# A change to a kernel

A Trainium2 kernel in raw Bass. Each change is traced through the code before it is run; then its result is given, and at the end why.

## The inputs

From the reference program:

~~~python
kernel_name = 'mk_cond_seq_d1_seqx_r8_c1e380'
~~~

The reference program's inputs, by name, type and shape:

~~~text
x: float32 [32, 32, 256]
pos_BxS: int32 [32, 32]
cond_2048: float32 [32, 256]
L0_cond_ln1_w: float32 [256]
L0_cond_ln1_tw: float32 [256, 256]
L0_cond_ln2_w: float32 [256]
L0_cond_ln2_tw: float32 [256, 256]
L0_cond_Wq: float32 [256, 256]
L0_cond_Wk: float32 [32, 256]
L0_cond_Wv: float32 [32, 256]
L0_cond_Wo: float32 [256, 256]
L0_cond_Wg: float32 [1024, 256]
L0_cond_Wu: float32 [1024, 256]
L0_cond_Wd: float32 [256, 1024]
~~~

## The kernel

This version passes the check below.

~~~python
from contextlib import ExitStack
import numpy as np
import concourse.bass as bass
from concourse import mybir
F32 = mybir.dt.float32
F32R = mybir.dt.float32r
I32 = mybir.dt.int32
ALU = mybir.AluOpType
ACT = mybir.ActivationFunctionType
AX = mybir.AxisListType
P = 128
BATCH, SEQ, HIDDEN = 32, 32, 256
HEADS, HD, INTER = 8, 32, 1024
TOKENS = BATCH * SEQ
HALF = HD // 2
KH = HIDDEN // P
QK = (HEADS + 1) * HD
QKV = QK + HD
BPT = P // SEQ
TILES = TOKENS // P
CT = 2
GROUPS = TILES // CT
GT = CT * P
GB = CT * BPT
HG = HEADS // BPT
CHUNKS = INTER // P
VB = BPT * HD
GU = 2 * KH * P
EPS = 1e-6
ROPE_BASE = 10000.0
RING = 3
A_COND, A_TW1 = 0, KH * BATCH
A_COLS = A_TW1 + KH * HIDDEN
S_LN1, S_LN2 = 0, KH
S_MASK = S_LN2 + KH
S_FREQ = S_MASK + BPT
S_COLS = S_FREQ + HALF
B_ID, B_TW2 = 0, P
B_WO = B_TW2 + KH * HIDDEN
B_COLS = B_WO + HG * HIDDEN
TURN = 2 * np.pi
TURN_1 = 6.28125
TURN_2 = float(np.float32(TURN - TURN_1))
ROUNDER = 1.5 * 2**23
PI_32 = 3.1415925
def block_program(nc, xT, x_tok, pos, pack_s, pack_a, w_qkv, pack_b, w_gu, w_d, out):
    with ExitStack() as ctx:
        def sb(name, shape, dt=F32):
            return ctx.enter_context(nc.sbuf_tensor(name, shape, dt))
        def sem(name):
            return ctx.enter_context(nc.semaphore(name))
        xt = sb("xt", [P, GROUPS, KH, GT])
        xk = sb("xk", [P, TILES, HIDDEN])
        pos_sb = sb("pos_sb", [P, TILES], I32)
        small = sb("small", [P, S_COLS])
        pa = sb("pa", [P, A_COLS])
        pb = sb("pb", [P, B_COLS])
        wqkv = sb("wqkv", [P, KH, QKV])
        wgu = sb("wgu", [P, CHUNKS, GU])
        wd = sb("wd", [P, CHUNKS, HIDDEN])
        cond = pa[:, A_COND:A_TW1].rearrange("p (k b) -> p k b", k=KH)
        tw1 = pa[:, A_TW1:A_COLS].rearrange("p (k n) -> p k n", k=KH)
        ln = [small[:, S_LN1:S_LN2], small[:, S_LN2:S_MASK]]
        mask = small[:, S_MASK:S_FREQ]
        freq = small[:, S_FREQ:S_COLS]
        ident = pb[:, B_ID:B_TW2]
        tw2 = pb[:, B_TW2:B_WO].rearrange("p (k n) -> p k n", k=KH)
        wo = pb[:, B_WO:B_COLS].rearrange("p (j n) -> p j n", j=HG)
        wqkv_h, wqkv_l = sb("wqkv_h", [P, KH, QKV], F32R), sb("wqkv_l", [P, KH, QKV], F32R)
        wgu_h, wgu_l = sb("wgu_h", [P, CHUNKS, GU], F32R), sb("wgu_l", [P, CHUNKS, GU], F32R)
        wd_h, wd_l = sb("wd_h", [P, CHUNKS, HIDDEN], F32R), sb("wd_l", [P, CHUNKS, HIDDEN], F32R)
        ang = sb("ang", [P, TILES, HALF])
        turns = sb("turns", [P, TILES, HALF])
        redu = [sb(f"redu{n}", [P, TILES, HALF]) for n in range(3)]
        sin_in = sb("sin_in", [P, TILES, HALF])
        cos_in = sb("cos_in", [P, TILES, HALF])
        cos = sb("cos", [P, TILES, HALF])
        sin = sb("sin", [P, 2, TILES, HALF])
        mod = [sb(f"mod{n}", [P, KH, BATCH]) for n in range(2)]
        half_neg = sb("half_neg", [P, CT])
        hx = sb("hx", [P, GROUPS, KH, GT])
        hx_h, hx_l = sb("hx_h", [P, GROUPS, KH, GT], F32R), sb("hx_l", [P, GROUPS, KH, GT], F32R)
        qkv_sb = sb("qkv_sb", [P, TILES, QKV])
        sq1, sq2 = sb("sq1", [P, CT, HIDDEN]), sb("sq2", [P, CT, HIDDEN])
        ss1, ms1, rstd1 = (sb(n, [P, CT]) for n in ("ss1", "ms1", "rstd1"))
        cos_r = sb("cos_r", [P, CT, 2, HALF])
        sin_r = sb("sin_r", [P, 2, CT, HALF])
        mask_r = sb("mask_r", [P, CT, BPT])
        rot_a = sb("rot_a", [P, CT, QK])
        rot_b = sb("rot_b", [P, CT, QK])
        qk_rot = sb("qk_rot", [P, CT, QK])
        qkT = sb("qkT", [P, CT, QK])
        kbd = sb("kbd", [P, CT, BPT, SEQ])
        vbd = sb("vbd", [P, CT, VB + BPT])
        top = sb("top", [P, CT * HG * BPT])
        below = sb("below", [P, CT * HG * P])
        prob = sb("prob", [P, CT * HG * P])
        probT = sb("probT", [P, CT * HG * P])
        inv = sb("inv", [P, CT * HG, BPT])
        ctxn = sb("ctxn", [P, CT * HG * P])
        ctxT = sb("ctxT", [P, CT * HG, P])
        ss2, ms2, rstd2 = (sb(n, [P, CT]) for n in ("ss2", "ms2", "rstd2"))
        xn = sb("xn", [P, CT, HIDDEN])
        h2 = sb("h2", [P, KH, GT])
        h2_h = sb("h2_h", [P, KH, GT], F32R)
        h2_l = sb("h2_l", [P, KH, GT], F32R)
        th = sb("th", [P, RING, GT])
        sg = sb("sg", [P, RING, GT])
        hf = sb("hf", [P, CHUNKS, GT])
        hf_h, hf_l = sb("hf_h", [P, CHUNKS, GT], F32R), sb("hf_l", [P, CHUNKS, GT], F32R)
        ps_a = ctx.enter_context(nc.psum_tensor("ps_a", [P, CT, 512], F32))
        ps_s = ctx.enter_context(nc.psum_tensor("ps_s", [P, 512], F32))
        ps_t = ctx.enter_context(nc.psum_tensor("ps_t", [P, 512], F32))
        ps_gu = ctx.enter_context(nc.psum_tensor("ps_gu", [P, RING, 2, GT], F32))
        ps_d = ctx.enter_context(nc.psum_tensor("ps_d", [P, CT, HIDDEN], F32))
        ctx_ps = ps_a[:, :, :].rearrange("p c (j n) -> p (c j) n", j=HG)
        in_small, in_pos, in_pa, in_wqkv, in_pb = (sem(n) for n in ("in_small", "in_pos", "in_pa", "in_wqkv", "in_pb"))
        in_xt = [sem(f"in_xt{n}") for n in range(3)]
        in_xk = [sem(f"in_xk{n}") for n in range(2)]
        in_wgu = [sem(f"in_wgu{n}") for n in range(4)]
        in_wd = [sem(f"in_wd{n}") for n in range(2)]
        out_done = sem("out_done")
        chain = sem("chain")
        half_ready = sem("half_ready")
        sin_ready = sem("sin_ready")
        mod_ps = sem("mod_ps")
        mod_ready = sem("mod_ready")
        ones_ready = sem("ones_ready")
        wqkv_hi, wqkv_lo = sem("wqkv_hi"), sem("wqkv_lo")
        wgu_hi, wgu_lo = sem("wgu_hi"), sem("wgu_lo")
        wd_hi, wd_lo = sem("wd_hi"), sem("wd_lo")
        hx_hi = sem("hx_hi")
        hx_ready = [sem(f"hx_ready{n}") for n in range(2)]
        hx_lo = [sem(f"hx_lo{n}") for n in range(2)]
        ss1_ready, ms1_ready, rstd1_ready = sem("ss1_ready"), sem("ms1_ready"), sem("rstd1_ready")
        tab_ready = sem("tab_ready")
        qkv_ready, qkv_copied = sem("qkv_ready"), sem("qkv_copied")
        rot_ready, qkv_used = sem("rot_ready"), sem("qkv_used")
        qk_ready, qkT_ready, kbd_ready, vbd_ready = sem("qk_ready"), sem("qkT_ready"), sem("kbd_ready"), sem("vbd_ready")
        scores_ready, top_ready, below_ready = sem("scores_ready"), sem("top_ready"), sem("below_ready")
        prob_ready, probT_ps, probT_ready = sem("prob_ready"), sem("probT_ps"), sem("probT_ready")
        ctx_ready, inv_ready, ctxn_ready, ctxT_ready = sem("ctx_ready"), sem("inv_ready"), sem("ctxn_ready"), sem("ctxT_ready")
        proj_ready, x2_ready = sem("proj_ready"), sem("x2_ready")
        ss2_ready, ms2_ready, rstd2_ready = sem("ss2_ready"), sem("ms2_ready"), sem("rstd2_ready")
        xn_ready, xnT_ps = sem("xn_ready"), sem("xnT_ps")
        h2_ready, h2_hi, h2_lo = sem("h2_ready"), sem("h2_hi"), sem("h2_lo")
        gu_ready, th_ready, sg_ready, hf_ready = sem("gu_ready"), sem("th_ready"), sem("sg_ready"), sem("hf_ready")
        hf_hi, hf_lo = sem("hf_hi"), sem("hf_lo")
        down_ready, final_ready = sem("down_ready"), sem("final_ready")
        out_v = out.rearrange("(t p) n -> p t n", p=P)
        block = ctx.enter_context(nc.Block())
        @block.sync
        def _(sp):
            sp.dma_start(pa[:, :], pack_a).then_inc(in_pa, 16)
            sp.dma_start(pos_sb[:, :], pos).then_inc(in_pos, 16)
            sp.dma_start(wqkv[:, :, :], w_qkv).then_inc(in_wqkv, 16)
            sp.dma_start(xk[:, 0:CT, :], x_tok[:, 0:CT]).then_inc(in_xk[0], 16)
            sp.dma_start(xt[:, 1], xT[:, 1]).then_inc(in_xt[1], 16)
            sp.dma_start(pb[:, :], pack_b).then_inc(in_pb, 16)
            sp.dma_start(xt[:, 2:GROUPS], xT[:, 2:GROUPS]).then_inc(in_xt[2], 16)
            sp.dma_start(wgu[:, 0:2, :], w_gu[:, 0:2]).then_inc(in_wgu[0], 16)
            sp.dma_start(wgu[:, 2:4, :], w_gu[:, 2:4]).then_inc(in_wgu[1], 16)
            sp.dma_start(xk[:, CT:TILES, :], x_tok[:, CT:TILES]).then_inc(in_xk[1], 16)
            for n in range(2, 4):
                sp.dma_start(wgu[:, 2 * n:2 * n + 2, :], w_gu[:, 2 * n:2 * n + 2]).then_inc(in_wgu[n], 16)
            for n in range(2):
                sp.dma_start(wd[:, 4 * n:4 * n + 4, :], w_d[:, 4 * n:4 * n + 4]).then_inc(in_wd[n], 16)
            for g in range(GROUPS - 1):
                sp.wait_ge(final_ready, g + 1)
                sp.dma_start(out_v[:, bass.ds(g * CT, CT), :], xk[:, bass.ds(g * CT, CT), :]).then_inc(out_done, 16)
            for c in range(CT):
                t = TILES - CT + c
                sp.wait_ge(final_ready, GROUPS + c)
                sp.dma_start(out_v[:, t, :], xk[:, t, :]).then_inc(out_done, 16)
            sp.wait_ge(out_done, 16 * (GROUPS - 1 + CT))
        def done(g, c, n):
            return g * CT + c + n
        def span(c, n, width):
            return slice(c * width, (c + n) * width)
        def bank_s(g, c, n):
            return ps_gu[:, 0].rearrange("p u t -> p (u t)") if (g, c) == (0, 1) else ps_s[:, :]
        def bank_t(g, c, n):
            return ps_gu[:, 1].rearrange("p u t -> p (u t)") if (g, c) == (0, 1) else ps_t[:, :]
        def bank_qkv(g, c):
            if g == 0:
                return ps_a[:, c, 0:QKV]
            return (ps_d[:, :, :].rearrange("p c n -> p (c n)"),
                    ps_gu[:, RING - 1].rearrange("p u t -> p (u t)"))[c][:, 0:QKV]
        def sums(g, c):
            return ps_s[:, 0:HIDDEN] if g == GROUPS - 1 and c == 1 else ps_d[:, c, :]
        def per_batch(m, g, c, n):
            return m[:, :, bass.ds(g * GB + c * BPT, n * BPT)].unsqueeze(3).broadcast_to([P, KH, n * BPT, SEQ])
        def by_batch(ap, c, n):
            return ap[:, :, span(c, n, P)].rearrange("p k (b s) -> p k b s", s=SEQ)
        def modulate_tiles(engine, g, c, n):
            return engine.tensor_tensor(by_batch(hx[:, g], c, n), by_batch(xt[:, g], c, n), per_batch(mod[0], g, c, n),
                                        ALU.mult)
        def low_tiles(engine, g, c, n):
            sl = span(c, n, P)
            return engine.tensor_tensor(hx_l[:, g, :, sl], hx[:, g, :, sl], hx_h[:, g, :, sl].bitcast(F32), ALU.subtract)
        def split_products(pe, ps, lhs_h, lhs_l, rhs_h, rhs_l, first, last):
            pe.matmul(ps, lhs_h, rhs_h, start=first, stop=False)
            pe.matmul(ps, lhs_h, rhs_l, start=False, stop=False)
            return pe.matmul(ps, lhs_l, rhs_h, start=False, stop=last)
        @block.tensor
        def _(pe):
            def norm_scale(n):
                w, loaded, bank = ((tw1, in_pa, ps_s), (tw2, in_pb, ps_t))[n]
                pe.wait_ge(loaded, 16)
                for f in range(KH):
                    for k in range(KH):
                        mm = pe.matmul(bank[:, span(f, 1, BATCH)], w[:, k, span(f, 1, P)], cond[:, k, :],
                                       start=(k == 0), stop=(k == KH - 1))
                mm.then_inc(mod_ps, 1)
            def qkv(g, c):
                if (g, c) == (1, 0):
                    pe.wait_ge(mod_ready, 2)
                if g > 1:
                    pe.wait_ge(qkv_copied, CT * (g - 2) + c + 1)
                n_lo, rest = (0, 0) if g == 0 else (1, CT)
                pe.wait_ge(hx_hi, done(g, c, 1))
                for step, (x, w) in enumerate(((hx_h, wqkv_h), (hx_l, wqkv_h), (hx_h, wqkv_l))):
                    if step == 1:
                        pe.wait_ge(hx_lo[n_lo], done(g, c, 1) - rest)
                    for k in range(KH):
                        if g == 0 and step == 0:
                            pe.wait_ge(wqkv_hi, k + 1)
                        if g == 0 and step == 2:
                            pe.wait_ge(wqkv_lo, k + 1)
                        mm = pe.matmul(bank_qkv(g, c), x[:, g, k, span(c, 1, P)], w[:, k, :],
                                       start=(step == 0 and k == 0), stop=(step == 2 and k == KH - 1))
                mm.then_inc(qkv_ready, 1)
            def scores(g, c0, n):
                if g == 0:
                    pe.wait_ge(mod_ready, 1)
                else:
                    pe.wait_ge(x2_ready, CT * g)
                pe.wait_ge(kbd_ready, done(g, c0, n))
                for c in range(c0, c0 + n):
                    for j in range(HG):
                        mm = pe.matmul(bank_s(g, c0, n)[:, span(c * HG + j, 1, P)], qkT[:, c, span(j, 1, P)],
                                       kbd[:, c].rearrange("p b t -> p (b t)"), start=True, stop=True)
                mm.then_inc(scores_ready, n)
            def turn_probs(g, c, n):
                pe.wait_ge(prob_ready, done(g, c, n))
                if g:
                    pe.wait_ge(h2_ready, CT * g)
                else:
                    pe.wait_ge(mod_ready, 2)
                for i in range(c * HG, (c + n) * HG):
                    mm = pe.transpose(bank_t(g, c, n)[:, span(i, 1, P)], prob[:, span(i, 1, P)], ident)
                mm.then_inc(probT_ps, n)
            def context(g, c, n):
                pe.wait_ge(probT_ready, done(g, c, n))
                pe.wait_ge(vbd_ready, done(g, c, n))
                pe.wait_ge(ones_ready, 1)
                if g:
                    pe.wait_ge(ctxn_ready, CT * g)
                else:
                    pe.wait_ge(rot_ready, done(g, c, n))
                for i in range(c * HG, (c + n) * HG):
                    mm = pe.matmul(ctx_ps[:, i, 0:VB + BPT], probT[:, span(i, 1, P)], vbd[:, i // HG, :],
                                   start=True, stop=True)
                mm.then_inc(ctx_ready, n)
            def project(g, c0, n):
                pe.wait_ge(ctxT_ready, done(g, c0, n))
                pe.wait_ge(below_ready, done(g, c0, n))
                for c in range(c0, c0 + n):
                    for j in range(HG):
                        mm = pe.matmul(bank_s(g, c0, n)[:, span(c, 1, HIDDEN)], ctxT[:, c * HG + j, :], wo[:, j, :],
                                       start=(j == 0), stop=(j == HG - 1))
                mm.then_inc(proj_ready, n)
            def turn_x(g, c0, n):
                pe.wait_ge(xn_ready, done(g, c0, n))
                pe.wait_ge(probT_ready, done(g, c0, n))
                for c in range(c0, c0 + n):
                    for k in range(KH):
                        mm = pe.transpose(bank_t(g, c0, n)[:, span(k * CT + c, 1, P)], xn[:, c, span(k, 1, P)], ident)
                mm.then_inc(xnT_ps, n)
            def gate_up(g, m):
                pe.wait_ge(h2_hi, CT * (g + 1))
                pe.wait_ge(h2_lo, CT * (g + 1))
                pe.wait_ge(wgu_hi, m // 2 + 1)
                pe.wait_ge(wgu_lo, m // 2 + 1)
                n = g * CHUNKS + m
                if n == RING - 1:
                    pe.wait_ge(qkv_copied, TILES - CT)
                if n >= RING:
                    pe.wait_ge(hf_ready, n - RING + 1)
                for part in range(2):
                    for k in range(KH):
                        w = slice((part * KH + k) * P, (part * KH + k + 1) * P)
                        mm = split_products(pe, ps_gu[:, n % RING, part, :], wgu_h[:, m, w], wgu_l[:, m, w],
                                            h2_h[:, k, :], h2_l[:, k, :], k == 0, k == KH - 1)
                mm.then_inc(gu_ready, 1)
            def down(g, c, m0, m1):
                if m0 == 0 and c == 0 and g:
                    pe.wait_ge(final_ready, g)
                for m in range(m0, m1):
                    pe.wait_ge(wd_hi, m // 4 + 1)
                    pe.wait_ge(wd_lo, m // 4 + 1)
                    pe.wait_ge(hf_hi, g * CHUNKS + m + 1)
                    pe.wait_ge(hf_lo, g * CHUNKS + m + 1)
                    sl = slice(c * P, (c + 1) * P)
                    mm = split_products(pe, sums(g, c), hf_h[:, m, sl], hf_l[:, m, sl], wd_h[:, m, :], wd_l[:, m, :],
                                        m == 0, m == CHUNKS - 1)
                if m1 == CHUNKS:
                    mm.then_inc(down_ready, 1)
            norm_scale(0)
            qkv(0, 0)
            qkv(0, 1)
            norm_scale(1)
            scores(0, 0, 1)
            qkv(1, 0)
            turn_probs(0, 0, 1)
            scores(0, 1, 1)
            qkv(1, 1)
            context(0, 0, 1)
            turn_probs(0, 1, 1)
            qkv(2, 0)
            context(0, 1, 1)
            project(0, 0, 1)
            qkv(2, 1)
            project(0, 1, 1)
            qkv(3, 0)
            turn_x(0, 0, 1)
            qkv(3, 1)
            turn_x(0, 1, 1)
            for g in range(GROUPS - 1):
                a = g + 1
                gate_up(g, 0)
                gate_up(g, 1)
                scores(a, 0, CT)
                for m in range(2, 5):
                    gate_up(g, m)
                turn_probs(a, 0, CT)
                gate_up(g, 5)
                context(a, 0, CT)
                gate_up(g, 6)
                down(g, 0, 0, 2)
                project(a, 0, CT)
                gate_up(g, 7)
                down(g, 0, 2, CHUNKS)
                turn_x(a, 0, CT)
                down(g, 1, 0, CHUNKS)
            g = GROUPS - 1
            for m in range(CHUNKS):
                gate_up(g, m)
            down(g, 0, 0, CHUNKS - 1)
            down(g, 1, 0, 2)
            down(g, 0, CHUNKS - 1, CHUNKS)
            down(g, 1, 2, CHUNKS)
        @block.vector
        def _(dve):
            steps = [0]
            def link(ins):
                steps[0] += 1
                ins.then_inc(chain, 1)
                dve.wait_ge(chain, steps[0])
            dve.memset(half_neg[:, :], -0.5).then_inc(half_ready, 1)
            def modulation(n):
                dve.wait_ge(mod_ps, n + 1)
                bank = (ps_s, ps_t)[n]
                for f in range(KH):
                    ins = dve.tensor_scalar(mod[n][:, f, :], bank[:, f * BATCH:(f + 1) * BATCH], 1.0, ln[n][:, f:f + 1],
                                            ALU.add, ALU.mult)
                ins.then_inc(mod_ready, 1)
                dve.wait_ge(mod_ready, n + 1)
            def modulate_x(c):
                dve.wait_ge(in_xt[0], 16)
                modulate_tiles(dve, 0, c, 1).then_inc(hx_ready[0], 1)
            def low_x(c):
                dve.wait_ge(hx_hi, c + 1)
                low_tiles(dve, 0, c, 1).then_inc(hx_lo[0], 1)
            def mean_square_1(g):
                dve.wait_ge(ss1_ready, CT * (g + 1))
                dve.tensor_scalar(ms1[:, :], ss1[:, :], 1.0 / HIDDEN, EPS, ALU.mult, ALU.add).then_inc(ms1_ready, 1)
            def angles():
                dve.wait_ge(in_pos, 16)
                dve.wait_ge(in_small, 16)
                link(dve.tensor_tensor(ang[:, :, :], pos_sb[:, :].unsqueeze(2).broadcast_to([P, TILES, HALF]),
                                       freq.unsqueeze(1).broadcast_to([P, TILES, HALF]), ALU.mult))
                link(dve.tensor_scalar(redu[2][:, :, :], ang[:, :, :], 1.0 / TURN, ROUNDER, ALU.mult, ALU.add))
                link(dve.tensor_scalar(turns[:, :, :], redu[2][:, :, :], -ROUNDER, None, ALU.add))
                link(dve.scalar_tensor_tensor(out=redu[0][:, :, :], in0=turns[:, :, :], scalar=-TURN_1,
                                              in1=ang[:, :, :], op0=ALU.mult, op1=ALU.add))
                link(dve.scalar_tensor_tensor(out=redu[1][:, :, :], in0=turns[:, :, :], scalar=-TURN_2,
                                              in1=redu[0][:, :, :], op0=ALU.mult, op1=ALU.add))
                link(dve.tensor_scalar(sin_in[:, :, :], redu[1][:, :, :], PI_32, -PI_32, ALU.min, ALU.max))
                link(dve.scalar_tensor_tensor(out=redu[0][:, :, :], in0=sin_in[:, :, :], scalar=-1.0,
                                              in1=sin_in[:, :, :], op0=ALU.mult, op1=ALU.min))
                link(dve.tensor_scalar(cos_in[:, :, :], redu[0][:, :, :], TURN / 4, None, ALU.add))
            def tables(g):
                if g == 0:
                    dve.wait_ge(sin_ready, 3)
                else:
                    dve.wait_ge(vbd_ready, CT * g)
                dve.wait_ge(rstd1_ready, g + 1)
                r = rstd1[:, :]
                dve.tensor_tensor(cos_r[:, :, :, :],
                                  cos[:, bass.ds(g * CT, CT), :].unsqueeze(2).broadcast_to([P, CT, 2, HALF]),
                                  r.unsqueeze(2).unsqueeze(3).broadcast_to([P, CT, 2, HALF]), ALU.mult)
                dve.tensor_tensor(sin_r[:, :, :, :], sin[:, :, bass.ds(g * CT, CT), :],
                                  r.unsqueeze(1).unsqueeze(3).broadcast_to([P, 2, CT, HALF]), ALU.mult)
                dve.tensor_tensor(mask_r[:, :, :], mask.unsqueeze(1).broadcast_to([P, CT, BPT]),
                                  r.unsqueeze(2).broadcast_to([P, CT, BPT]), ALU.mult).then_inc(tab_ready, 1)
            def raw(g, cs):
                return qkv_sb[:, g * CT + cs.start:g * CT + cs.stop, :] if g else ps_a[:, cs, :]
            def rotate_b(g, c, n):
                dve.wait_ge(tab_ready, g + 1)
                if g:
                    dve.wait_ge(qkv_copied, CT * g)
                else:
                    dve.wait_ge(qkv_ready, c + n)
                if g:
                    dve.wait_ge(qk_ready, CT * g)
                cs = slice(c, c + n)
                q = raw(g, cs)[:, :, 0:QK].rearrange("p c (h d) -> p c h d", d=HD)
                b = rot_b[:, cs, :].rearrange("p c (h d) -> p c h d", d=HD)
                for half in range(2):
                    to, frm = span(half, 1, HALF), span(1 - half, 1, HALF)
                    dve.tensor_tensor(b[:, :, :, to], q[:, :, :, frm],
                                      sin_r[:, half, cs].unsqueeze(2).broadcast_to([P, n, HEADS + 1, HALF]), ALU.mult)
            def rotate_a(g, c, n):
                cs = slice(c, c + n)
                q = raw(g, cs)[:, :, 0:QK].rearrange("p c (h d) -> p c h d", d=HD)
                a = rot_a[:, cs, :].rearrange("p c (h d) -> p c h d", d=HD)
                dve.tensor_tensor(a, q, cos_r[:, cs, :, :].rearrange("p c u d -> p c (u d)").unsqueeze(2)
                                  .broadcast_to([P, n, HEADS + 1, HD]), ALU.mult).then_inc(rot_ready, n)
            def add_rotation(g, c, n):
                cs = slice(c, c + n)
                dve.wait_ge(rot_ready, done(g, c, n))
                dve.tensor_tensor(qk_rot[:, cs, :], rot_a[:, cs, :], rot_b[:, cs, :], ALU.add).then_inc(qk_ready, n)
            def spread_v(g, c, n):
                if g:
                    dve.wait_ge(ctx_ready, CT * g)
                cs = slice(c, c + n)
                v = raw(g, cs)[:, :, QK:QKV].unsqueeze(2).broadcast_to([P, n, BPT, HD])
                dve.tensor_tensor(vbd[:, cs, 0:VB].rearrange("p c (b d) -> p c b d", b=BPT), v,
                                  mask_r[:, cs, :].unsqueeze(3).broadcast_to([P, n, BPT, HD]),
                                  ALU.mult).then_inc(vbd_ready, n)
            def turn_qk(g, c, n):
                dve.wait_ge(qk_ready, done(g, c, n))
                if g:
                    dve.wait_ge(scores_ready, CT * g)
                cs = slice(c, c + n)
                dve.transpose(qkT[:, cs, :].rearrange("p c n -> p (c n)"),
                              qk_rot[:, cs, :].rearrange("p c n -> p (c n)")).then_inc(qkT_ready, n)
            def spread_k(g, c, n):
                dve.wait_ge(qkT_ready, done(g, c, n))
                cs = slice(c, c + n)
                dve.tensor_tensor(kbd[:, cs, :, :],
                                  qkT[:, cs, HEADS * HD:QK].unsqueeze(2).broadcast_to([P, n, BPT, SEQ]),
                                  mask.unsqueeze(1).unsqueeze(3).broadcast_to([P, n, BPT, SEQ]),
                                  ALU.mult).then_inc(kbd_ready, n)
            def by_row(ap):
                return ap.rearrange("p (n t) -> p n t", t=SEQ)
            def take_max(g, c, n):
                dve.wait_ge(scores_ready, done(g, c, n))
                s = by_row(bank_s(g, c, n)[:, span(c, n, HG * P)])
                t = top[:, span(c, n, HG * BPT)]
                dve.tensor_reduce(t, s, AX.X, ALU.max).then_inc(top_ready, n)
            def take_below(g, c, n):
                rows = n * HG * BPT
                s = by_row(bank_s(g, c, n)[:, span(c, n, HG * P)])
                t = top[:, span(c, n, HG * BPT)]
                dve.wait_ge(top_ready, done(g, c, n))
                if g:
                    dve.wait_ge(prob_ready, CT * g)
                dve.tensor_tensor(by_row(below[:, span(c, n, HG * P)]), s, t.unsqueeze(2).broadcast_to([P, rows, SEQ]),
                                  ALU.subtract).then_inc(below_ready, n)
            def invert(g, c, n):
                ns = span(c, n, HG)
                dve.wait_ge(ctx_ready, done(g, c, n))
                dve.reciprocal(inv[:, ns, :], ctx_ps[:, ns, VB:VB + BPT]).then_inc(inv_ready, n)
            def normalise(g, c, n):
                ns = span(c, n, HG)
                dve.wait_ge(inv_ready, done(g, c, n))
                dve.tensor_tensor(ctxn[:, span(c, n, HG * P)].rearrange("p (n b d) -> p n b d", b=BPT, d=HD),
                                  ctx_ps[:, ns, 0:VB].rearrange("p n (b d) -> p n b d", d=HD),
                                  inv[:, ns, :].unsqueeze(3).broadcast_to([P, n * HG, BPT, HD]),
                                  ALU.mult).then_inc(ctxn_ready, n)
            def turn_ctx(g, c, n):
                dve.wait_ge(ctxn_ready, done(g, c, n))
                if g:
                    dve.wait_ge(proj_ready, CT * g)
                dve.transpose(ctxT[:, span(c, n, HG), :].rearrange("p n t -> p (n t)"),
                              ctxn[:, span(c, n, HG * P)]).then_inc(ctxT_ready, n)
            def add_attention(g, c, n):
                dve.wait_ge(proj_ready, done(g, c, n))
                dve.wait_ge(ss1_ready, CT * (g + 1))
                x = xk[:, bass.ds(g * CT + c, n), :].rearrange("p c n -> p (c n)")
                dve.tensor_tensor(x, bank_s(g, c, n)[:, span(c, n, HIDDEN)], x, ALU.add).then_inc(x2_ready, n)
            def mean_square_2(g, c, n):
                dve.wait_ge(ss2_ready, done(g, c, n))
                dve.tensor_scalar(ms2[:, c:c + n], ss2[:, c:c + n], 1.0 / HIDDEN, EPS,
                                  ALU.mult, ALU.add).then_inc(ms2_ready, n)
            def scale_x(g, c0, n):
                dve.wait_ge(rstd2_ready, done(g, c0, n))
                if g:
                    dve.wait_ge(xnT_ps, CT * g)
                for c in range(c0, c0 + n):
                    ins = dve.tensor_scalar(xn[:, c, :], xk[:, g * CT + c, :], rstd2[:, c:c + 1], None, ALU.mult)
                ins.then_inc(xn_ready, n)
            def modulate_x2(g, c, n):
                dve.wait_ge(xnT_ps, done(g, c, n))
                if g:
                    dve.wait_ge(h2_hi, CT * g)
                t = bank_t(g, c, n).rearrange("p (k n) -> p k n", k=KH)
                dve.tensor_tensor(by_batch(h2, c, n), by_batch(t, c, n), per_batch(mod[1], g, c, n),
                                  ALU.mult).then_inc(h2_ready, n)
            def low_x2(g, c, n):
                sl = span(c, n, P)
                dve.wait_ge(h2_hi, done(g, c, n))
                dve.tensor_tensor(h2_l[:, :, sl], h2[:, :, sl], h2_h[:, :, sl].bitcast(F32),
                                  ALU.subtract).then_inc(h2_lo, n)
            def gated(g, m):
                n = g * CHUNKS + m
                dve.wait_ge(th_ready, n + 1)
                if n >= RING:
                    dve.wait_ge(hf_ready, n - RING + 1)
                dve.scalar_tensor_tensor(out=sg[:, n % RING], in0=th[:, n % RING], scalar=1.0,
                                         in1=ps_gu[:, n % RING, 0, :], op0=ALU.add, op1=ALU.mult).then_inc(sg_ready, 1)
            def hidden(g, m):
                n = g * CHUNKS + m
                dve.wait_ge(sg_ready, n + 1)
                if g:
                    dve.wait_ge(hf_lo, n - CHUNKS + 1)
                dve.tensor_tensor(hf[:, m], sg[:, n % RING], ps_gu[:, n % RING, 1, :], ALU.mult).then_inc(hf_ready, 1)
            def finish(g):
                dve.wait_ge(down_ready, CT * (g + 1))
                x = xk[:, bass.ds(g * CT, CT), :]
                dve.scalar_tensor_tensor(out=x, in0=ps_d[:, :, :], scalar=0.5, in1=x,
                                         op0=ALU.mult, op1=ALU.add).then_inc(final_ready, 1)
            def finish_last(c):
                t = TILES - CT + c
                dve.wait_ge(down_ready, t + 1)
                dve.scalar_tensor_tensor(out=xk[:, t, :], in0=sums(GROUPS - 1, c), scalar=0.5, in1=xk[:, t, :],
                                         op0=ALU.mult, op1=ALU.add).then_inc(final_ready, 1)
            angles()
            modulation(0)
            for c in range(CT):
                modulate_x(c)
            dve.tensor_copy(vbd[:, :, VB:VB + BPT], mask.unsqueeze(1).broadcast_to([P, CT, BPT])).then_inc(ones_ready, 1)
            low_x(0)
            low_x(1)
            mean_square_1(0)
            tables(0)
            for stage in (rotate_b, rotate_a, add_rotation, turn_qk, spread_k):
                stage(0, 0, 1)
            rotate_b(0, 1, 1)
            rotate_a(0, 1, 1)
            take_max(0, 0, 1)
            take_below(0, 0, 1)
            modulation(1)
            add_rotation(0, 1, 1)
            spread_v(0, 0, 1)
            turn_qk(0, 1, 1)
            spread_k(0, 1, 1)
            spread_v(0, 1, 1)
            take_max(0, 1, 1)
            take_below(0, 1, 1)
            invert(0, 0, 1)
            normalise(0, 0, 1)
            turn_ctx(0, 0, 1)
            add_attention(0, 0, 1)
            invert(0, 1, 1)
            normalise(0, 1, 1)
            turn_ctx(0, 1, 1)
            mean_square_2(0, 0, 1)
            scale_x(0, 0, 1)
            add_attention(0, 1, 1)
            mean_square_2(0, 1, 1)
            modulate_x2(0, 0, 1)
            scale_x(0, 1, 1)
            low_x2(0, 0, 1)
            modulate_x2(0, 1, 1)
            low_x2(0, 1, 1)
            mean_square_1(1)
            tables(1)
            rotate_b(1, 0, CT)
            rotate_a(1, 0, CT)
            for g in range(GROUPS - 1):
                a, b = g + 1, g + 2
                add_rotation(a, 0, CT)
                turn_qk(a, 0, CT)
                spread_k(a, 0, CT)
                gated(g, 0)
                spread_v(a, 0, CT)
                hidden(g, 0)
                gated(g, 1)
                hidden(g, 1)
                take_max(a, 0, CT)
                take_below(a, 0, CT)
                gated(g, 2)
                hidden(g, 2)
                gated(g, 3)
                hidden(g, 3)
                gated(g, 4)
                hidden(g, 4)
                if g:
                    finish(g - 1)
                gated(g, 5)
                hidden(g, 5)
                invert(a, 0, CT)
                normalise(a, 0, CT)
                turn_ctx(a, 0, CT)
                gated(g, 6)
                hidden(g, 6)
                if b < GROUPS:
                    mean_square_1(b)
                add_attention(a, 0, CT)
                gated(g, 7)
                hidden(g, 7)
                mean_square_2(a, 0, CT)
                if b < GROUPS:
                    tables(b)
                scale_x(a, 0, CT)
                if b < GROUPS:
                    rotate_b(b, 0, CT)
                modulate_x2(a, 0, CT)
                low_x2(a, 0, CT)
                if b < GROUPS:
                    rotate_a(b, 0, CT)
            g = GROUPS - 1
            for m in range(CHUNKS):
                gated(g, m)
                hidden(g, m)
                if m == 0:
                    finish(g - 1)
            for c in range(CT):
                finish_last(c)
        @block.scalar
        def _(act):
            act.dma_start(small[:, :], pack_s).then_inc(in_small, 16)
            act.dma_start(xt[:, 0], xT[:, 0]).then_inc(in_xt[0], 16)
            def squares_1(g):
                if g == 0:
                    act.wait_ge(in_xk[0], 16)
                else:
                    act.wait_ge(in_xk[1], 16)
                    act.wait_ge(ms1_ready, g)
                for c in range(CT):
                    act.activation(sq1[:, c, :], xk[:, g * CT + c, :], ACT.Square,
                                   accum_out=ss1[:, c:c + 1]).then_inc(ss1_ready, 1)
            def squares_2(g, c0, n):
                act.wait_ge(x2_ready, done(g, c0, n))
                for c in range(c0, c0 + n):
                    act.activation(sq2[:, c, :], xk[:, g * CT + c, :], ACT.Square,
                                   accum_out=ss2[:, c:c + 1]).then_inc(ss2_ready, 1)
            def high_x(g, c, n):
                if g:
                    act.wait_ge(hx_ready[1], done(g, c, n) - CT)
                else:
                    act.wait_ge(hx_ready[0], c + n)
                sl = span(c, n, P)
                act.activation(hx_h[:, g, :, sl], hx[:, g, :, sl], ACT.Copy).then_inc(hx_hi, n)
            def copy_qkv(g, c):
                act.wait_ge(qkv_ready, done(g, c, 1))
                act.activation(qkv_sb[:, g * CT + c, :], bank_qkv(g, c), ACT.Copy).then_inc(qkv_copied, 1)
            def high_x2(g, c, n):
                act.wait_ge(h2_ready, done(g, c, n))
                if g:
                    act.wait_ge(gu_ready, CHUNKS * g)
                sl = span(c, n, P)
                act.activation(h2_h[:, :, sl], h2[:, :, sl], ACT.Copy).then_inc(h2_hi, n)
            def exps(g, c, n):
                act.wait_ge(below_ready, done(g, c, n))
                if g:
                    act.wait_ge(probT_ps, CT * g)
                sl = span(c, n, HG * P)
                act.activation(prob[:, sl], below[:, sl], ACT.Exp, scale=float(HD) ** -0.5).then_inc(prob_ready, n)
            def copy_probT(g, c, n):
                act.wait_ge(probT_ps, done(g, c, n))
                if g:
                    act.wait_ge(ctx_ready, CT * g)
                sl = span(c, n, HG * P)
                act.activation(probT[:, sl], bank_t(g, c, n)[:, sl], ACT.Copy).then_inc(probT_ready, n)
            def tanh(g, m):
                n = g * CHUNKS + m
                act.wait_ge(gu_ready, n + 1)
                if n >= RING:
                    act.wait_ge(sg_ready, n - RING + 1)
                act.activation(th[:, n % RING], ps_gu[:, n % RING, 0, :], ACT.Tanh, scale=0.5).then_inc(th_ready, 1)
            def high_hidden(g, m):
                n = g * CHUNKS + m
                act.wait_ge(hf_ready, n + 1)
                if g:
                    act.wait_ge(down_ready, CT * g)
                act.activation(hf_h[:, m], hf[:, m], ACT.Copy).then_inc(hf_hi, 1)
            def high_gu(n):
                act.wait_ge(in_wgu[n], 16)
                act.activation(wgu_h[:, 2 * n:2 * n + 2, :], wgu[:, 2 * n:2 * n + 2, :], ACT.Copy).then_inc(wgu_hi, 1)
            def high_down(n):
                act.wait_ge(in_wd[n], 16)
                act.activation(wd_h[:, 4 * n:4 * n + 4, :], wd[:, 4 * n:4 * n + 4, :], ACT.Copy).then_inc(wd_hi, 1)
            act.wait_ge(chain, 6)
            for half, sign in enumerate((-1.0, 1.0)):
                act.activation(sin[:, half], sin_in[:, :, :], ACT.Sin, scale=sign).then_inc(sin_ready, 1)
            act.wait_ge(in_wqkv, 16)
            for k in range(KH):
                act.activation(wqkv_h[:, k, :], wqkv[:, k, :], ACT.Copy).then_inc(wqkv_hi, 1)
            high_x(0, 0, 1)
            squares_1(0)
            high_x(0, 1, 1)
            act.wait_ge(chain, 8)
            act.activation(cos[:, :, :], cos_in[:, :, :], ACT.Sin).then_inc(sin_ready, 1)
            high_x(1, 0, CT)
            high_x(2, 0, CT)
            high_gu(0)
            exps(0, 0, 1)
            copy_qkv(1, 0)
            copy_probT(0, 0, 1)
            exps(0, 1, 1)
            copy_qkv(1, 1)
            copy_probT(0, 1, 1)
            high_x(3, 0, CT)
            copy_qkv(2, 0)
            high_gu(1)
            squares_2(0, 0, 1)
            copy_qkv(2, 1)
            squares_2(0, 1, 1)
            copy_qkv(3, 0)
            squares_1(1)
            high_x2(0, 0, 1)
            copy_qkv(3, 1)
            high_x2(0, 1, 1)
            high_gu(2)
            high_gu(3)
            for g in range(GROUPS - 1):
                a, b = g + 1, g + 2
                tanh(g, 0)
                tanh(g, 1)
                high_hidden(g, 0)
                high_hidden(g, 1)
                tanh(g, 2)
                exps(a, 0, CT)
                tanh(g, 3)
                high_hidden(g, 2)
                if g == 0:
                    high_down(0)
                if b < GROUPS:
                    squares_1(b)
                tanh(g, 4)
                copy_probT(a, 0, CT)
                high_hidden(g, 3)
                if g == 0:
                    high_down(1)
                tanh(g, 5)
                high_hidden(g, 4)
                tanh(g, 6)
                high_hidden(g, 5)
                high_hidden(g, 6)
                tanh(g, 7)
                squares_2(a, 0, CT)
                high_hidden(g, 7)
                high_x2(a, 0, CT)
            g = GROUPS - 1
            for m in range(CHUNKS):
                tanh(g, m)
                if m:
                    high_hidden(g, m - 1)
            high_hidden(g, CHUNKS - 1)
        @block.gpsimd
        def _(pool):
            def power_1(g):
                pool.wait_ge(ms1_ready, g + 1)
                if g:
                    pool.wait_ge(tab_ready, g)
                pool.tensor_tensor(rstd1[:, :], ms1[:, :], half_neg[:, :], ALU.pow).then_inc(rstd1_ready, 1)
            def power_2(g, c, n):
                pool.wait_ge(ms2_ready, done(g, c, n))
                if g:
                    pool.wait_ge(xn_ready, CT * g)
                pool.tensor_tensor(rstd2[:, c:c + n], ms2[:, c:c + n], half_neg[:, c:c + n],
                                   ALU.pow).then_inc(rstd2_ready, n)
            def low_hidden(g, m):
                n = g * CHUNKS + m
                pool.wait_ge(hf_hi, n + 1)
                pool.tensor_tensor(hf_l[:, m], hf[:, m], hf_h[:, m].bitcast(F32), ALU.subtract).then_inc(hf_lo, 1)
            def modulate_x(g):
                pool.wait_ge(in_xt[min(g, 2)], 16)
                modulate_tiles(pool, g, 0, CT).then_inc(hx_ready[1], CT)
            def low_x(g):
                pool.wait_ge(hx_hi, CT * (g + 1))
                low_tiles(pool, g, 0, CT).then_inc(hx_lo[1], CT)
            def low_gu(n):
                sl = slice(2 * n, 2 * n + 2)
                pool.wait_ge(wgu_hi, n + 1)
                pool.tensor_tensor(wgu_l[:, sl, :], wgu[:, sl, :], wgu_h[:, sl, :].bitcast(F32),
                                   ALU.subtract).then_inc(wgu_lo, 1)
            def low_down(n):
                sl = slice(4 * n, 4 * n + 4)
                pool.wait_ge(wd_hi, n + 1)
                pool.tensor_tensor(wd_l[:, sl, :], wd[:, sl, :], wd_h[:, sl, :].bitcast(F32),
                                   ALU.subtract).then_inc(wd_lo, 1)
            for k in range(KH):
                pool.wait_ge(wqkv_hi, k + 1)
                pool.tensor_tensor(wqkv_l[:, k, :], wqkv[:, k, :], wqkv_h[:, k, :].bitcast(F32),
                                   ALU.subtract).then_inc(wqkv_lo, 1)
            pool.wait_ge(half_ready, 1)
            power_1(0)
            pool.wait_ge(mod_ready, 1)
            modulate_x(1)
            modulate_x(2)
            low_x(1)
            low_x(2)
            low_gu(0)
            modulate_x(3)
            low_x(3)
            power_2(0, 0, 1)
            power_2(0, 1, 1)
            low_gu(1)
            power_1(1)
            low_gu(2)
            low_gu(3)
            for g in range(GROUPS - 1):
                a = g + 1
                for m in range(CHUNKS - 1):
                    low_hidden(g, m)
                    if g == 0 and m in (2, 4):
                        low_down(m // 2 - 1)
                    if m == CHUNKS - 3 and a + 1 < GROUPS:
                        power_1(a + 1)
                power_2(a, 0, CT)
                low_hidden(g, CHUNKS - 1)
            for m in range(CHUNKS):
                low_hidden(GROUPS - 1, m)
def kernel(**inputs):
    import concourse.bacc as bacc
    from concourse.bass_utils import run_bass_kernel_spmd as run
    a = {n.replace("L0_cond_", ""): np.ascontiguousarray(v) for n, v in inputs.items()}
    def rows(w, parts):
        return w.reshape(parts, P, -1).transpose(1, 0, 2)
    x2d = a["x"].reshape(TOKENS, HIDDEN)
    xT = x2d.T.reshape(KH, P, GROUPS, GT).transpose(1, 2, 0, 3)
    x_tok = rows(x2d, TILES)
    pos = a["pos_BxS"].reshape(TILES, P).T
    batch_of = np.arange(P) // SEQ
    mask = (batch_of[:, None] == np.arange(BPT)[None, :]).astype(np.float32)
    exponent = np.arange(0, HD, 2, dtype=np.float32) / np.float32(HD)
    freq = np.broadcast_to(np.float32(1.0) / np.float32(ROPE_BASE) ** exponent, (P, HALF))
    pack_s = np.concatenate([a["ln1_w"].reshape(KH, P).T, a["ln2_w"].reshape(KH, P).T, mask, freq], axis=1)
    pack_a = np.concatenate([rows(a["cond_2048"].T, KH).reshape(P, -1), rows(a["ln1_tw"].T, KH).reshape(P, -1)], axis=1)
    w_qkv = rows(np.concatenate([a["Wq"], a["Wk"], a["Wv"]], axis=0).T, KH)
    pack_b = np.concatenate([np.eye(P, dtype=np.float32), rows(a["ln2_tw"].T, KH).reshape(P, -1),
                             rows(a["Wo"].T, HG).reshape(P, -1)], axis=1)
    w_gu = np.stack([a["Wg"], a["Wu"]]).reshape(2, CHUNKS, P, KH, P).transpose(4, 1, 0, 3, 2).reshape(P, CHUNKS, GU)
    w_d = rows(a["Wd"].T, CHUNKS)
    nc = bacc.Bacc("TRN2", target_bir_lowering=False, num_devices=1)
    arrays, args = {}, []
    for name, v in (("xT", xT), ("x_tok", x_tok), ("pos", pos), ("pack_s", pack_s), ("pack_a", pack_a), ("w_qkv", w_qkv),
                    ("pack_b", pack_b), ("w_gu", w_gu), ("w_d", w_d)):
        v = np.ascontiguousarray(v)
        arrays["in_" + name] = v
        args.append(nc.dram_tensor("in_" + name, v.shape, mybir.dt.from_np(v.dtype), kind="ExternalInput").ap())
    args.append(nc.dram_tensor("out_x", (TOKENS, HIDDEN), F32, kind="ExternalOutput").ap())
    block_program(nc, *args)
    r = run(nc, [arrays], core_ids=[0])
    return r.results[0]["out_x"].reshape(BATCH, SEQ, HIDDEN)
~~~

## The check

Each version is built for the chip and then run in the instruction-level simulator with its race detector on. The run must end, and the outputs must be finite and agree with the reference within bounds. A version can fail by a data race, a semaphore race, a deadlock, NaN or inf, wrong values, a read of memory that it has not written, or a refusal by the build. The simulator fills memory that was never written with NaN and refuses most reads of bytes that still belong to an earlier tile. The race detector takes semaphore waits and drains, with what follows from them, as order. Queue order serves between TensorE's matmuls and transposes, except in the row-tile case below; on another engine it does not order a compute instruction's write after an earlier compute instruction's read, whatever the distance. It also counts as data races, when nothing orders them, two engines on one PSUM bank and 32-partition quadrant, reads included; two matmuls from different row tiles of one tiling mode into one bank and quadrant; and two Pool instructions in which different Q7 cores both read or both write the same 16 partitions, the cores being counted from each operand's start partition. A wait on an engine's compute instruction covers its earlier compute instructions. Most reads of SBUF or PSUM bytes last written under another tensor's name are refused, padding included.

## Change 1, to the kernel above

~~~diff
--- before.py
+++ after.py
@@ -166,11 +166,11 @@
             for n in range(2):
                 sp.dma_start(wd[:, 4 * n:4 * n + 4, :], w_d[:, 4 * n:4 * n + 4]).then_inc(in_wd[n], 16)
             for g in range(GROUPS - 1):
-                sp.wait_ge(final_ready, g + 1)
+                sp.wait_ge(final_ready, CT * (g + 1))
                 sp.dma_start(out_v[:, bass.ds(g * CT, CT), :], xk[:, bass.ds(g * CT, CT), :]).then_inc(out_done, 16)
             for c in range(CT):
                 t = TILES - CT + c
-                sp.wait_ge(final_ready, GROUPS + c)
+                sp.wait_ge(final_ready, t + 1)
                 sp.dma_start(out_v[:, t, :], xk[:, t, :]).then_inc(out_done, 16)
             sp.wait_ge(out_done, 16 * (GROUPS - 1 + CT))
         def done(g, c, n):
@@ -186,8 +186,7 @@
                 return ps_a[:, c, 0:QKV]
             return (ps_d[:, :, :].rearrange("p c n -> p (c n)"),
                     ps_gu[:, RING - 1].rearrange("p u t -> p (u t)"))[c][:, 0:QKV]
-        def sums(g, c):
-            return ps_s[:, 0:HIDDEN] if g == GROUPS - 1 and c == 1 else ps_d[:, c, :]
+        sums = (ps_d[:, 0, :], ps_a[:, 1, 0:HIDDEN])
         def per_batch(m, g, c, n):
             return m[:, :, bass.ds(g * GB + c * BPT, n * BPT)].unsqueeze(3).broadcast_to([P, KH, n * BPT, SEQ])
         def by_batch(ap, c, n):
@@ -213,8 +212,6 @@
                                        start=(k == 0), stop=(k == KH - 1))
                 mm.then_inc(mod_ps, 1)
             def qkv(g, c):
-                if (g, c) == (1, 0):
-                    pe.wait_ge(mod_ready, 2)
                 if g > 1:
                     pe.wait_ge(qkv_copied, CT * (g - 2) + c + 1)
                 n_lo, rest = (0, 0) if g == 0 else (1, CT)
@@ -256,6 +253,8 @@
                 pe.wait_ge(ones_ready, 1)
                 if g:
                     pe.wait_ge(ctxn_ready, CT * g)
+                if g > 1:
+                    pe.wait_ge(final_ready, CT * (g - 1))
                 else:
                     pe.wait_ge(rot_ready, done(g, c, n))
                 for i in range(c * HG, (c + n) * HG):
@@ -295,14 +294,14 @@
                 mm.then_inc(gu_ready, 1)
             def down(g, c, m0, m1):
                 if m0 == 0 and c == 0 and g:
-                    pe.wait_ge(final_ready, g)
+                    pe.wait_ge(final_ready, CT * g)
                 for m in range(m0, m1):
                     pe.wait_ge(wd_hi, m // 4 + 1)
                     pe.wait_ge(wd_lo, m // 4 + 1)
                     pe.wait_ge(hf_hi, g * CHUNKS + m + 1)
                     pe.wait_ge(hf_lo, g * CHUNKS + m + 1)
                     sl = slice(c * P, (c + 1) * P)
-                    mm = split_products(pe, sums(g, c), hf_h[:, m, sl], hf_l[:, m, sl], wd_h[:, m, :], wd_l[:, m, :],
+                    mm = split_products(pe, sums[c], hf_h[:, m, sl], hf_l[:, m, sl], wd_h[:, m, :], wd_l[:, m, :],
                                         m == 0, m == CHUNKS - 1)
                 if m1 == CHUNKS:
                     mm.then_inc(down_ready, 1)
@@ -314,12 +313,12 @@
             qkv(1, 0)
             turn_probs(0, 0, 1)
             scores(0, 1, 1)
+            context(0, 0, 1)
             qkv(1, 1)
-            context(0, 0, 1)
             turn_probs(0, 1, 1)
+            project(0, 0, 1)
+            context(0, 1, 1)
             qkv(2, 0)
-            context(0, 1, 1)
-            project(0, 0, 1)
             qkv(2, 1)
             project(0, 1, 1)
             qkv(3, 0)
@@ -337,12 +336,15 @@
                 gate_up(g, 5)
                 context(a, 0, CT)
                 gate_up(g, 6)
-                down(g, 0, 0, 2)
+                down(g, 0, 0, 4)
                 project(a, 0, CT)
                 gate_up(g, 7)
-                down(g, 0, 2, CHUNKS)
-                turn_x(a, 0, CT)
-                down(g, 1, 0, CHUNKS)
+                down(g, 0, 4, 7)
+                down(g, 1, 0, 2)
+                for c in range(CT):
+                    turn_x(a, c, 1)
+                down(g, 0, 7, CHUNKS)
+                down(g, 1, 2, CHUNKS)
             g = GROUPS - 1
             for m in range(CHUNKS):
                 gate_up(g, m)
@@ -527,15 +529,10 @@
                 if g:
                     dve.wait_ge(hf_lo, n - CHUNKS + 1)
                 dve.tensor_tensor(hf[:, m], sg[:, n % RING], ps_gu[:, n % RING, 1, :], ALU.mult).then_inc(hf_ready, 1)
-            def finish(g):
-                dve.wait_ge(down_ready, CT * (g + 1))
-                x = xk[:, bass.ds(g * CT, CT), :]
-                dve.scalar_tensor_tensor(out=x, in0=ps_d[:, :, :], scalar=0.5, in1=x,
-                                         op0=ALU.mult, op1=ALU.add).then_inc(final_ready, 1)
-            def finish_last(c):
-                t = TILES - CT + c
+            def finish(g, c):
+                t = g * CT + c
                 dve.wait_ge(down_ready, t + 1)
-                dve.scalar_tensor_tensor(out=xk[:, t, :], in0=sums(GROUPS - 1, c), scalar=0.5, in1=xk[:, t, :],
+                dve.scalar_tensor_tensor(out=xk[:, t, :], in0=sums[c], scalar=0.5, in1=xk[:, t, :],
                                          op0=ALU.mult, op1=ALU.add).then_inc(final_ready, 1)
             angles()
             modulation(0)
@@ -599,7 +596,8 @@
                 gated(g, 4)
                 hidden(g, 4)
                 if g:
-                    finish(g - 1)
+                    for c in range(CT):
+                        finish(g - 1, c)
                 gated(g, 5)
                 hidden(g, 5)
                 invert(a, 0, CT)
@@ -610,16 +608,19 @@
                 if b < GROUPS:
                     mean_square_1(b)
                 add_attention(a, 0, CT)
-                gated(g, 7)
-                hidden(g, 7)
-                mean_square_2(a, 0, CT)
                 if b < GROUPS:
                     tables(b)
-                scale_x(a, 0, CT)
+                mean_square_2(a, 0, CT)
+                gated(g, 7)
+                for c in range(CT):
+                    scale_x(a, c, 1)
+                hidden(g, 7)
                 if b < GROUPS:
                     rotate_b(b, 0, CT)
-                modulate_x2(a, 0, CT)
-                low_x2(a, 0, CT)
+                modulate_x2(a, 0, 1)
+                modulate_x2(a, 1, 1)
+                low_x2(a, 0, 1)
+                low_x2(a, 1, 1)
                 if b < GROUPS:
                     rotate_a(b, 0, CT)
             g = GROUPS - 1
@@ -627,9 +628,10 @@
                 gated(g, m)
                 hidden(g, m)
                 if m == 0:
-                    finish(g - 1)
+                    for c in range(CT):
+                        finish(g - 1, c)
             for c in range(CT):
-                finish_last(c)
+                finish(g, c)
         @block.scalar
         def _(act):
             act.dma_start(small[:, :], pack_s).then_inc(in_small, 16)
@@ -721,10 +723,10 @@
             copy_qkv(2, 1)
             squares_2(0, 1, 1)
             copy_qkv(3, 0)
-            squares_1(1)
             high_x2(0, 0, 1)
             copy_qkv(3, 1)
             high_x2(0, 1, 1)
+            squares_1(1)
             high_gu(2)
             high_gu(3)
             for g in range(GROUPS - 1):
@@ -751,10 +753,11 @@
                 tanh(g, 6)
                 high_hidden(g, 5)
                 high_hidden(g, 6)
+                squares_2(a, 0, CT)
                 tanh(g, 7)
-                squares_2(a, 0, CT)
                 high_hidden(g, 7)
-                high_x2(a, 0, CT)
+                for c in range(CT):
+                    high_x2(a, c, 1)
             g = GROUPS - 1
             for m in range(CHUNKS):
                 tanh(g, m)
~~~

### Trace

1. The hunks, in order.
- SP: the `final_ready` thresholds become 2, 4, 6, 7, 8.
- `sums` becomes `ps_d[:, 0, :]` and `ps_a[:, 1, 0:HIDDEN]`.
- `qkv(1, 0)` loses its wait on `mod_ready`.
- `context` gains `final_ready >= CT * (g - 1)` for g > 1; the `else` now also covers g = 1.
- `down` waits `final_ready >= CT * g` and writes `sums[c]`.
- The PE prologue is reordered.
- PE loop: `down` is cut differently and `turn_x` runs per tile (`ps_t`, `xnT_ps`, `xn_ready`).
- `finish` runs per tile, at all three call sites.
- DVE loop: `tables` and `mean_square_2` move before `gated(g, 7)`; `scale_x`, `modulate_x2` and `low_x2` run per tile.
- ACT: `squares_1(1)` moves later, `squares_2` moves before `tanh(g, 7)`, and `high_x2` runs per tile.

2. PSUM layout. `ps_a` takes 2 banks, `ps_s` 1, `ps_t` 1, `ps_gu` 3 (3 x 2 x 256 fp32) and `ps_d` 1, which makes 8 banks. The change allocates nothing. `sums[1]` is 256 fp32 columns in the second bank of `ps_a`, legal as a matmul output and as the single PSUM input of `finish`.

3. `final_ready`. `finish(g, c)` adds 1 for tile t = 0..7, so the value is t + 1 after tile t. SP waits 2, 4, 6 for the pairs, then 7 and 8 for t = 6 and 7. `down_ready` is raised by `down(g, 0, 7, 8)` and then `down(g, 1, 2, 8)`, so the wait `t + 1` in `finish` names the right tile. The counts agree.

4. `sums[1]` shares its bank with `ctx_ps` rows 2 and 3. Can `down(0, 1, 0, 2)` overwrite context that DVE still reads? It follows `project(1, 0, 2)`, which waits `ctxT_ready >= 4`; `turn_ctx` waited `ctxn_ready >= 4` from `normalise`, the last reader. That direction is closed.
Can `context(2)` overwrite the sum? It waits `final_ready >= 2`, raised by `finish(0, 1)`; `context(3)` waits 4. On DVE those `finish` calls follow `hidden(g, 4)`, which needs only `gate_up(g, 4)`, issued before `context`, so no cycle forms. `down(3, 1, ...)` follows `down(3, 0, 0, 7)` with `final_ready >= 6`. The two accumulation groups that now interleave sit in different banks, so neither `start=True` clears the other's bits.

5. `context(1)` now also waits `rot_ready >= 4`. `rotate_a(1, 0, CT)` raises it from 2 to 4 before the DVE loop, so the wait is met.

6. The removed `mod_ready >= 2` wait. `qkv(1, 0)` writes `ps_d`, while `modulation(1)` reads `ps_t`. Its inputs keep `hx_hi >= 3` and `hx_lo[1] >= 1`. The next PE instruction, `turn_probs(0, 0, 1)`, writes `ps_t` and has its own `pe.wait_ge(mod_ready, 2)`, so that bank stays guarded.

7. Prologue order.
- `context(0, 0, 1)` needs `copy_probT(0, 0, 1)`, which sits behind `copy_qkv(1, 0)` and so needs `qkv(1, 0)`, already issued.
- `project(0, 0, 1)` needs `turn_ctx(0, 0, 1)`; on DVE that follows `take_below(0, 1, 1)`, fed by the earlier `scores(0, 1, 1)`.
- `context(0, 1, 1)` needs `copy_probT(0, 1, 1)`, behind `copy_qkv(1, 1)`; `qkv(1, 1)` is earlier.
- `qkv(2, 0)` keeps `qkv_copied >= 1`.
- `squares_1(1)` follows `high_x2(0, 1, 1)`; DVE needs it at `mean_square_1(1)`, after `low_x2(0, 1, 1)`, and `add_attention(1)` still waits `ss1_ready >= 4`.

Every wait points at an earlier producer.

8. Loop trip g = 0, checked for a cycle.
- `tables(2)` needs `power_1(2)`, which follows `low_hidden(0, 5)` and needs `mean_square_1(2)`, earlier on DVE.
- `add_attention(1)` needs `project(1)`, behind `down(0, 0, 0, 4)`, which needs `hf_lo >= 4` and `wd_lo >= 1`.
- `squares_2(1)` needs `x2_ready >= 4` from `add_attention(1)`, and `tanh(0, 7)` needs `gate_up(0, 7)`.
- `down(0, 0, 4, 7)` needs `low_hidden(0, 6)`, which needs `high_hidden(0, 6)`, placed before `squares_2`.
- `scale_x(1, c, 1)` needs `power_2(1)`, which adds 2; the waits 3 and 4 are both met by that one increment.
- `turn_x` needs `xn_ready` 3 and 4, raised before `hidden(0, 7)`.

The trip can complete, and trips 1 and 2 have the same shape.

9. The moved `tables(b)` writes `cos_r`, `sin_r` and `mask_r`. It waits `vbd_ready >= CT * b` from `spread_v(a)`, the last reader, and that wait covers the earlier DVE reads by the rotations. On `h2_h`, `high_x2(a, c, 1)` keeps `gu_ready >= CHUNKS * a`; `low_x2` follows it through `h2_hi`. Both buffers are ordered.

10. `ps_t` under the per-tile split. `bank_t` returns another bank only `if (g, c) == (0, 1)`; for a = 1, 2, 3 both tiles use `ps_t[:, :]`, one bank. In trip a = 1:
- `turn_x(1, 0, 1)` writes columns 0..127 and 256..383 and raises `xnT_ps` to 3.
- `turn_x(1, 1, 1)` writes columns 128..255 and 384..511 on all 128 partitions and raises `xnT_ps` to 4.
- `modulate_x2(1, 0, 1)` waits `dve.wait_ge(xnT_ps, done(g, c, n))`, which is 3, and reads tile 0's columns of `ps_t`.

Is that DVE read ordered against the writes of `turn_x(1, 1, 1)`?

From the PE side, `turn_x(1, 1, 1)` waits `xn_ready >= 4` (from `scale_x(1, 1, 1)`, earlier on DVE than the read) and `probT_ready >= 4`. Neither follows the read.

From the DVE side, the waits between `scale_x(1, 1, 1)` and the read are `sg_ready >= 8`, `tab_ready >= 3`, `qkv_copied >= 4`, `qk_ready >= 4`, `xnT_ps >= 3` and `h2_hi >= 2`. All of these come from instructions that need nothing later on PE than `turn_x(1, 0, 1)`.

Before the change the single wait was 4, raised by the last transpose of both tiles. The columns are disjoint, but the Trainium skill, "PSUM — Partial Sum Buffer", states that two engines on one bank and quadrant collide even at disjoint columns, and that the guard must go by bank. The check counts such a pair as a data race. A TensorE write and a VectorE read of `ps_t` are left with no order. The same holds for a = 2 (wait 5, second write raises 6) and a = 3 (wait 7, second write raises 8).

11. After the read, `turn_probs(a + 1)` waits `h2_ready >= CT * (a + 1)`, reached by the second `modulate_x2`, so the later reuse of `ps_t` is guarded.

12. Weighing. The counts, the reuse of `ps_a` and the reorderings close, and no build refusal or cycle turned up. The one fault is the missing order in step 10, which exists on every schedule because no semaphore chain links the two accesses. The forecast is a PSUM bank conflict on `ps_t` in the first loop trip, between `turn_x(1, 1, 1)` and `modulate_x2(1, 0, 1)`.

Verdict before the run: it fails with a data race (chance of passing: 5 in 100).

### Result

The version failed with a data race.

~~~text
PsumBankConflict: PSUM bank conflict (core 0): DVE READ(ps_t) and the earlier PE WRITE(ps_t) both use PSUM bank 3, partitions 0-31, and nothing orders them: the earlier instruction is PE instruction #219 and engine DVE is only synchronized with PE instructions through #217.
Prior Instruction I-440 :  PE Matmult out=[dt.float32@ps_t_set+384:[[512, 128], [1, 128]]] in=[dt.float32@pb_set:[[1152, 128], [1, 128]], dt.float32@xn_set+384:[[512, 128], [1, 128]]] start_tensor_calc=True stop_tensor_calc=True is_transpose=True tile_size=(128, 128) tile_position=(0, 0)  update:S[xnT_ps]++1
Current Instruction I-1514 : DVE TensorTensor wait:S[h2_hi]>=2 out=[dt.float32@h2_set:[[512, 128], [256, 2], [1, 128]]] in=[dt.float32@ps_t_set:[[512, 128], [256, 2], [1, 128]], dt.float32@mod1_set+8:[[64, 128], [32, 2], [1, 4], [0, 32]]] op=AluOpType.mult  update:S[h2_ready]++1
~~~

## Trying a fix

Step 10 found it: I-440, PE #219, is the last transpose of `turn_x(1, 1, 1)`; I-1514 is `modulate_x2(1, 0, 1)`, synchronized only through #217. Its `xnT_ps` wait must be 4. Trip 0 keeps the per-tile count, since `scale_x(0, 1, 1)` follows `modulate_x2(0, 0, 1)`.

~~~diff
--- before.py
+++ after.py
@@ -506,5 +506,5 @@
                 ins.then_inc(xn_ready, n)
             def modulate_x2(g, c, n):
-                dve.wait_ge(xnT_ps, done(g, c, n))
+                dve.wait_ge(xnT_ps, CT * (g + 1) if g else done(g, c, n))
                 if g:
                     dve.wait_ge(h2_hi, CT * g)
~~~

For g = 1, 2, 3 both `modulate_x2` calls wait for 4, 6, 8, so no PE write of that trip's `turn_x` remains open at either read of `ps_t`. The second `turn_x` needs `scale_x(a, 1, 1)`, earlier on DVE, and finished `copy_probT`, so no cycle forms. For g = 0 the tiles use separate banks and the wait is unchanged. The remaining risk is a second fault hidden in the reordered loop or prologue; none was found. Chance of passing: 88 in 100.

The patched version passed the check.

The run confirms that a wait for both `turn_x` calls closes the fault and that no second one showed; no chip was used. It cures the fault and gives up the overlap of `modulate_x2(a, 0, 1)`, and of what waits on it, with `turn_x(a, 1, 1)`. Two corrections: "Trip 0 keeps the per-tile count" concerns the prologue, since loop trip 0 calls `modulate_x2(1, c, 1)`; "must be 4" is too strong, because separate banks would do.

## Why change 1 failed

The rule that decides is the one step 10 takes from the Trainium skill, "PSUM — Partial Sum Buffer": order by bank and quadrant, whatever the columns. Before the change, `turn_x(a, 0, CT)` raised `xnT_ps` once, on its last transpose, and the per-tile prologue put tile (0, 1) in `ps_gu[:, 1]`. A chip would be harmed too if the accesses overlap: that page reports `PSUM_COLLISION` and wrong read data.

The trace in hindsight. Step 10 decided it: it found both tiles in one bank, counted the two increments and named the pair of accesses that the check then refused. Step 12 weighed it as the one fault, and the run of the patched version showed no other. The patched version keeps the per-tile `turn_x` calls, `sums[1]` in `ps_a`, the removed `mod_ready` wait and the reorderings; these pass the simulator's check, which settles nothing about the chip.

To carry over. When a TensorE stage that fills one PSUM bank is split into per-tile calls with their own increments, check whether another engine's wait for the first tile lets it read or write while the next tile is still written into the same bank and 32-partition quadrant; disjoint columns do not separate them.
